# A change to a kernel

A Trainium2 kernel in raw Bass. Each change is traced through the code before it is run; then its result is given, and at the end why.

## The inputs

From the reference program:

~~~python
kernel_name = 'mk_perceiver_d2_seqx_r4_3369b1'
~~~

The reference program's inputs, by name, type and shape:

~~~text
x: float32 [2, 256, 256]
ctx_768: float32 [2, 4096, 192]
L0_xattn_Wq: float32 [256, 1024]
L0_xattn_Wk: float32 [192, 1024]
L0_xattn_Wv: float32 [192, 1024]
L0_xattn_Wo: float32 [1024, 256]
L0_xattn_bo: float32 [256]
L0_xattn_q_down: float32 [256, 32]
L0_xattn_q_up: float32 [32, 1024]
L0_xattn_q_alpha: float32 [1]
L0_xattn_k_down: float32 [192, 32]
L0_xattn_k_up: float32 [32, 1024]
L0_xattn_k_alpha: float32 [1]
L0_xattn_v_down: float32 [192, 32]
L0_xattn_v_up: float32 [32, 1024]
L0_xattn_v_alpha: float32 [1]
L0_xattn_o_down: float32 [1024, 32]
L0_xattn_o_up: float32 [32, 256]
L0_xattn_o_alpha: float32 [1]
L0_xattn_Wk_ipa: float32 [192, 1024]
L0_xattn_Wv_ipa: float32 [192, 1024]
L0_attn_W_in: float32 [1288, 256]
L0_attn_b_in: float32 [1288]
L0_attn_conv_w: float32 [768, 4]
L0_attn_conv_b: float32 [768]
L0_attn_dt_bias: float32 [8]
L0_attn_A_log: float32 [8]
L0_attn_D: float32 [8]
L0_attn_norm_w: float32 [512]
L0_attn_W_out: float32 [256, 512]
L0_attn_b_out: float32 [256]
L0_ffn_gate_w: float32 [8, 256]
L0_ffn_w_gate: float32 [8, 128, 256]
L0_ffn_w_up: float32 [8, 128, 256]
L0_ffn_w_down: float32 [8, 256, 128]
L1_xattn_Wq: float32 [256, 256]
L1_xattn_bq: float32 [256]
L1_xattn_Wk: float32 [192, 256]
L1_xattn_bk: float32 [256]
L1_xattn_Wv: float32 [192, 256]
L1_xattn_bv: float32 [256]
L1_xattn_Wo: float32 [256, 256]
L1_xattn_bo: float32 [256]
L1_xattn_ln_gamma: float32 [256]
L1_xattn_ln_beta: float32 [256]
L1_attn_w_q: float32 [256, 256]
L1_attn_w_k: float32 [256, 256]
L1_attn_w_v: float32 [256, 256]
L1_attn_w_o: float32 [256, 256]
L1_ffn_gate_w: float32 [8, 256]
L1_ffn_beta: float32 [8]
L1_ffn_gate_proj_w: float32 [8, 256, 512]
L1_ffn_up_proj_w: float32 [8, 256, 512]
L1_ffn_down_proj_w: float32 [8, 512, 256]
L1_ffn_shared_gate_w: float32 [1, 256, 512]
L1_ffn_shared_up_w: float32 [1, 256, 512]
L1_ffn_shared_down_w: float32 [1, 512, 256]
~~~

## The kernel

This version passes the check below. Parts that the changes do not touch are left out, as marked.

~~~python
from contextlib import ExitStack
import numpy as np
import concourse.bass as bass
from concourse import mybir
from concourse.alu_op_type import AluOpType as ALU
F32 = mybir.dt.float32
F32R = mybir.dt.float32r
U32 = mybir.dt.uint32
ACT = mybir.ActivationFunctionType
AX = mybir.AxisListType.X
P = 128
B = 2
L = 256
D = 256
T = B * L
TT = T // P
DC = D // P
CD = 192
CB = CD - P
N = 4096
KT = N // P
# ... lines 22 to 29 left out
        self.ones = self.sbuf(ctx, "ones", [P, P])
        self.psum = ctx.enter_context(nc.psum_tensor("psum_banks", [P, 8, BANK], F32))
        self.context_parts = nc.dram_tensor("ctx_parts", (B, 3, P, N), F32, kind="Internal").ap()
    def sbuf(self, ctx, name, shape, dtype=F32, side=None):
        return ctx.enter_context(self.nc.sbuf_tensor(self.unused(name), shape, dtype, side=side or "left"))
    def sem(self, ctx, name, lasting=False):
        semaphore = (self.program if lasting else ctx).enter_context(self.nc.semaphore(self.unused(name)))
        if not lasting:
            assert semaphore.num not in self.counted, "a semaphore that hasn't been cleared since its last use"
            self.counted.add(semaphore.num)
        return semaphore
# ... lines 41 to 46 left out
            def _(pool):
                for first, last in zip(firsts, lasts):
                    pool.sem_clear(range(first, last + 1))
# ... lines 50 to 62 left out
            def _(sp):
                sp.dma_start(core.x[:, :, :],
                             core.args["x"].rearrange("b (t p) d -> p (b t) d", p=P)).then_inc(x_in, 16)
                start_large(sp)
                sp.wait_ge(x_in, 16)
            @block.scalar
            def _(act):
                start_small(act)
            @block.gpsimd
            def _(pool):
                pool.memset(core.ident[:, :], 0.0).then_inc(zeroed, 1)
                pool.memset(core.ones[:, :], 1.0)
                pool.wait_ge(zeroed, 1)
                pool.affine_select(out=core.ident[:, :], in_=core.ident[:, :], compare_op=ALU.not_equal, fill=1.0,
                                   base=0, pattern=[[-1, P]], channel_multiplier=1)
def layernorm_transposed(core, xnT, tag, meanwhile=None, rows=None):
    nc, psum = core.nc, core.psum
# ... lines 80 to 94 left out
            def _(sp):
                if meanwhile:
                    meanwhile(sp)
# ... lines 98 to 114 left out
            def _(act):
                act.wait_ge(has_moments, TT + 1)
                act.activation(std[:, :], moments[:, :, 1], ACT.Sqrt, bias=eps[:, :]).then_inc(has_std, 1)
                act.wait_ge(transposed, TT)
                act.activation(xnT[:, 0, :], psum[:, 0, :], ACT.Copy)
# ... lines 120 to 130 left out
QUADS = H0 // 4
RANK = 32
IPA = 4
SCALE0 = HD0 ** -0.5
CHUNK = 512
CHUNKS = N // CHUNK
STEPS = KT // 2
# ... lines 138 to 170 left out
    nc, psum = core.nc, core.psum
# ... lines 172 to 185 left out
            def _(sp):
                for i, w in enumerate((wk, wv)):
                    sp.wait_ge(lo_ready, 2 * i + 2)
                    sp.dma_start(w_parts[i], w[:, :, :].bitcast(F32)).then_inc(parts_stored, 16)
# ... lines 190 to 228 left out
            def _(act):
                for j, n in enumerate("kv"):
                    out = wk if n == "k" else wv
                    for c in range(2):
                        act.wait_ge(summed, 4 * j + 2 * c + 2)
                        act.activation(out[:, 2 * c, :], raw[n][:, c, :], ACT.Copy).then_inc(hi_ready, 1)
def l0_queries(core, wq, xnT, qT, last, tokens):
    nc, psum = core.nc, core.psum
# ... lines 237 to 241 left out
            def _(sp):
                for dst, src in last.pairs:
                    sp.dma_start(dst, src).then_inc(last.arrived, 16)
                for step in range(tokens.SLOTS):
                    tokens.start(sp, step)
# ... lines 247 to 256 left out
            def _(dve):
                for j in range(PAIRS):
                    dve.wait_ge(q_done, j + 1)
                    dve.tensor_copy(qT[:, j, :], psum[:, j % 4, :]).then_inc(q_kept, 1)
# ... lines 261 to 271 left out
        at = quad % QUADS * QW0
        sp.dma_start(self.wv_q[:, :, :].bitcast(F32), self.w_parts[1, :, :, at:at + QW0]).then_inc(self.wv_in, 16)
def own_half(chunk, parity):
    rows = slice(CB, P) if parity == 0 else slice(0, CB)
# ... lines 276 to 285 left out
    s.arrived = core.sem(ctx, "ipa_in")
    return s
def l0_last_weights_and_context(core, last, qT, p_ipaT, parts_stored, first_w, tokens, started, cA_hi, cA_lo, cB):
    nc, psum = core.nc, core.psum
    HK = H0 * IPA
    G, SLOTS, STEPS_C = tokens.G, tokens.SLOTS, tokens.STEPS
# ... lines 292 to 305 left out
        k_done = core.sem(ctx, "k_ipa_done")
        k_ready = core.sem(ctx, "k_ipa_ready")
        sT_done = core.sem(ctx, "sT_ipa_done")
        sT_kept = core.sem(ctx, "sT_ipa_kept")
        s_done = core.sem(ctx, "s_ipa_done")
# ... lines 311 to 330 left out
            def _(pool):
                pool.memset(k_block[:, :, :, :], 0.0).then_inc(consts, 1)
# ... lines 333 to 467 left out
class ContextLoads:
    G = 4
    SLOTS = 4
    STEPS = KT // G
    def __init__(self, core, ctx, b):
        self.core, self.b = core, b
        self.tok = core.sbuf(ctx, f"ctx_tok_b{b}", [P, self.SLOTS, self.G, 2 * P])
        self.arrived = [core.sem(ctx, f"ctx_arrived{i}_b{b}") for i in range(self.SLOTS)]
    def start(self, sp, step):
        rows = slice(step * self.G * P, (step + 1) * self.G * P)
        slot = step % self.SLOTS
# ... lines 479 to 524 left out
def l0_attention(core, keep, late, first_w, cA_hi, cA_lo, cB, qT, p_ipaT):
    nc, psum = core.nc, core.psum
    QW = 4 * HD0
# ... lines 528 to 530 left out
    SLOTS = 4
# ... lines 532 to 543 left out
        keys = core.sbuf(ctx, "keys", [P, 2, 2, N], F32R)
        values = core.sbuf(ctx, "values", [P, KT, QW])
# ... lines 546 to 552 left out
        probs = core.sbuf(ctx, "probs", [P, SLOTS, 2, 2, L])
        sums = core.sbuf(ctx, "sums", [P, 2, 2, L])
        raw = core.sbuf(ctx, "raw_out", [P, 2, L])
        sem = lambda n: core.sem(ctx, n)
# ... lines 557 to 559 left out
        k_done, v_done = sem("k_done"), sem("v_done")
        k_hi = sem("k_hi")
        k_lo = sem("k_lo")
        v_kept = sem("v_kept")
# ... lines 564 to 572 left out
        s_done = sem("scores_done")
        p_ready = sem("probs_ready")
        pv_done = sem("pv_done")
# ... lines 576 to 1097 left out
        cA_hi = core.sbuf(late, "cA_hi", [P, N], F32R, side="right")
        cA_lo = core.sbuf(late, "cA_lo", [P, N], F32R, side="right")
        cB = core.sbuf(late, "cB", [P, N], F32R, side="right")
# ... lines 1101 to 1117 left out
XT = DIN // P
CT = XT + 2
# ... lines 1120 to 1124 left out
    nc, psum = core.nc, core.psum
    with ExitStack() as ctx:
        turned = core.sem(ctx, tag + "_w_turned")
        kept = [core.sem(ctx, f"{tag}_w_kept{i}") for i in range(2)]
# ... lines 1129 to 1139 left out
            def _(act):
                for i, (src, dst) in enumerate(items):
                    if i % 2 == 0:
                        rows, cols = src.shape
                        act.wait_ge(turned, i + 1)
                        act.activation(dst, psum[0:cols, i % 8, 0:rows], ACT.Copy).then_inc(kept[0], 1)
            @block.vector
            def _(dve):
                for i, (src, dst) in enumerate(items):
                    if i % 2 == 1:
                        rows, cols = src.shape
                        dve.wait_ge(turned, i + 1)
                        dve.tensor_copy(dst, psum[0:cols, i % 8, 0:rows]).then_inc(kept[1], 1)
# ... lines 1153 to 1155 left out
    arrived = [core.sem(ctx, f"{tag}_arrived{i}", lasting=True) for i in range(2)]
# ... lines 1157 to 1162 left out
        def _(sp):
            start(sp, 0)
        @block.scalar
        def _(act):
            start(act, 1)
# ... lines 1168 to 1171 left out
        def _(sp):
            for semaphore, count in loads:
                sp.wait_ge(semaphore, count)
# ... lines 1175 to 1177 left out
    nc, psum = core.nc, core.psum
# ... lines 1179 to 1197 left out
            def _(pool):
                pool.memset(xpad[:, :, :, 0:TAPS - 1], 0.0).then_inc(padded, 1)
# ... lines 1200 to 1263 left out
    nc, psum = core.nc, core.psum
# ... lines 1265 to 1348 left out
            def _(act):
                for u in range(UNITS):
                    act.wait_ge(gap_ready, 2 * u + 2)
                    if u >= 2:
                        act.wait_ge(mix_ready, u - 1)
                    act.activation(decay[:, u % 2, :], gap[:, u % 2, :], ACT.Exp).then_inc(decay_ready, 1)
# ... lines 1355 to 1381 left out
    nc, psum = core.nc, core.psum
    with ExitStack() as ctx:
        sq = core.sbuf(ctx, "y_squared", [P, XT, T])
# ... lines 1385 to 1388 left out
        squared = core.sem(ctx, "y_squared_ready")
# ... lines 1390 to 1397 left out
            def _(pool):
                pool.memset(eps[:, :], SSM_EPS).then_inc(biased, 1)
                for c in range(1, XT, 2):
                    pool.tensor_tensor(s.y[:, c, :], s.y[:, c, :], s.z[:, c, :], ALU.mult).then_inc(gated, 1)
                pool.tensor_tensor(core.x[:, :, :], core.x[:, :, :], s.b_out[:, None, :].to_broadcast([P, TT, D]),
                                   ALU.add).then_inc(biased, 1)
# ... lines 1404 to 1458 left out
    s.arrived = core.sem(ctx, "ssm_arrived", lasting=True)
# ... lines 1460 to 1501 left out
    s.bias = core.sbuf(ctx, tag + "_beta", [P, EX])
    s.arrived = core.sem(ctx, tag + "_gate_in")
# ... lines 1504 to 1510 left out
def route(core, xnT, w, beta, top, weight, tag, sort=None):
    nc, psum = core.nc, core.psum
    with ExitStack() as ctx:
        gate, bias, gate_in, loads = w.gate, w.bias, w.arrived, w.loads
# ... lines 1515 to 1519 left out
        index = core.sbuf(ctx, tag + "_index", [P, TT, 8], U32)
# ... lines 1521 to 1536 left out
            def _(pool):
                pool.iota(number[:, :], pattern=[[1, EX]], base=0, channel_multiplier=0,
                          allow_small_or_imprecise_dtypes=True).then_inc(numbered, 1)
                if sort is not None:
                    sort_constants(pool, sort, numbered)
# ... lines 1542 to 1555 left out
            def _(act):
                act.wait_ge(logit_ready, 1)
                act.activation(e[:, :, :], logit[:, :, :], ACT.Exp, scale=-1.0).then_inc(exp_ready, 1)
# ... lines 1559 to 1616 left out
    s.arrived = core.sem(ctx, "l1w_first_arrived", lasting=True)
# ... lines 1618 to 1625 left out
    nc, psum, a = core.nc, core.psum, core.args
# ... lines 1627 to 1655 left out
                def _(sp):
                    for dst, src in w_l1.pairs:
                        sp.dma_start(dst, src).then_inc(w_l1.arrived, 16)
# ... lines 1659 to 1696 left out
                def _(act):
                    for e in range(EX):
                        act.wait_ge(gate_done, e + 1)
                        if e >= 2:
                            act.wait_ge(hidden_ready, e - 1)
                        act.activation(act_gate[:, e % 2, :], psum[:, 2, :], ACT.Silu).then_inc(silu_ready, 1)
# ... lines 1703 to 1726 left out
MT = M1 // P
# ... lines 1728 to 1731 left out
RAW_SLOTS = 3
# ... lines 1733 to 1744 left out
    s.arrived = [core.sem(ctx, f"moe1_w_arrived{i}", lasting=True) for i in range(RAW_SLOTS)]
# ... lines 1746 to 1759 left out
    s.before = core.sbuf(ctx, "tokens_before", [P, P])
# ... lines 1761 to 1768 left out
    s.slot = core.sbuf(ctx, "choice_slot", [P, CHOICES], U32)
# ... lines 1770 to 1784 left out
def l1_mixture(core, s):
    nc, psum, a = core.nc, core.psum, core.args
    with ExitStack() as ctx:
# ... lines 1788 to 1793 left out
        w_gu, wd, arrived = s.w_gu, s.wd, s.arrived
# ... lines 1795 to 1809 left out
        sem = lambda n: core.sem(ctx, "moe1_" + n)
# ... lines 1811 to 1823 left out
        routed, _ = routed_weights(core)
# ... lines 1825 to 1840 left out
        with nc.Block() as block:
# ... lines 1842 to 2090 left out
            def _(pool):
                def split_down(lot):
                    slot, raw = lot % 2, lot % RAW_SLOTS
# ... lines 2094 to 2110 left out
H1, HD1 = 16, 16
GROUP = 4
GROUPS = H1 // GROUP
GD = GROUP * HD1
VW = HD1 + 1
HEAD_PAIRS = H1 // 2
SCALE1 = HD1 ** -0.5
NORM_EPS = 1e-12
def l1x_queries(core, s, first):
    nc, psum = core.nc, core.psum
    with ExitStack() as ctx:
# ... lines 2122 to 2124 left out
        sq = core.sbuf(ctx, "q1_squared", [P, TT, D])
        ss = core.sbuf(ctx, "q1_sum_squares", [P, TT])
        norm = core.sbuf(ctx, "q1_norm", [P, TT])
# ... lines 2128 to 2132 left out
        squared = core.sem(ctx, "q1_ss_ready")
# ... lines 2134 to 2141 left out
            def _(sp):
                for c in range(C_SLOTS):
                    load_context_parts(sp, core, 0, s.c, c)
                sp.wait_ge(s.arrived, 16 * len(s.pairs))
# ... lines 2146 to 2160 left out
            def _(pool):
                pool.memset(qn[:, :, :, 3, :], 0.0).then_inc(padded, 1)
# ... lines 2163 to 2197 left out
def l1x_weights(core, s, first):
    nc = core.nc
    with ExitStack() as ctx:
        raw = first.raw
        hi = core.sem(ctx, "wkv1_hi")
        with nc.Block() as block:
            @block.sync
            def _(sp):
                with nc.allow_non_contiguous_dma(reason="vectors of a few hundred elements as columns"):
                    for dst, src in s.pairs:
                        sp.dma_start(dst, src).then_inc(s.arrived, 16)
            @block.scalar
            def _(act):
                act.wait_ge(first.arrived, 16 * len(first.pairs))
                for c in range(2):
                    act.activation(s.wkv[:, 2 * c, :], raw[:, c, :, :].rearrange("p k n -> p (k n)"),
                                   ACT.Copy).then_inc(hi, 1)
            @block.vector
            def _(dve):
                for c in range(2):
                    dve.wait_ge(hi, c + 1)
                    dve.tensor_tensor(s.wkv[:, 2 * c + 1, :], raw[:, c, :, :].rearrange("p k n -> p (k n)"),
                                      s.wkv[:, 2 * c, :].bitcast(F32), ALU.subtract)
C_SLOTS = 3
C_PARTS_AT = 210912
def context_part_buffers(core, ctx):
    c = Tiles()
    c.parts = core.nc.alloc_sbuf_tensor_at(core.unused("c1_parts"), [P, 3, C_SLOTS, CHUNK], F32R, offset=C_PARTS_AT)
    c.arrived = [[core.sem(ctx, f"c1_arrived{i}_b{b}") for i in range(C_SLOTS)] for b in range(B)]
    return c
def load_context_parts(sp, core, b, c, n):
# ... lines 2229 to 2240 stand in the diff
        sem = lambda n: core.sem(ctx, n)
        k_done = sem("k1_done")
        k_hi = sem("k1_hi")
        k_lo = sem("k1_lo")
        squared = sem("k1_squared_ready")
        v_done = sem("v1_done")
        v_kept = sem("v1_kept")
        n_done = sem("k1_norms_done")
        n_read = sem("k1_norms_read")
        n_step = sem("k1_norm_step")
        pairs_padded = sem("k_pairs_padded")
        sq_summed = sem("k1_squares_summed")
# ... lines 2253 to 2284 stand in the diff
                                             start=n == 0, stop=n == len(passes) - 1)
                        last.then_inc(k_done, 1)
                def project_values(c, slot):
                    for half in range(2):
                        pe.wait_ge(v_kept, c * 2 + half + 1)
                        for j in range(2):
                            g = 2 * half + j
                            for n, (part, operand) in enumerate(passes):
                                last = pe.matmul(psum[:, 4 + half, j * D:(j + 1) * D], operand[:, slot, g * P:(g + 1) * P],
                                                 s.wkv[:, part, D:2 * D], start=n == 0, stop=n == len(passes) - 1)
                        last.then_inc(v_done, 1)
                def sum_squares(c):
                    pe.wait_ge(sq_summed, c + 1)
                    pe.wait_ge(n_read, c + 1)
# ... lines 2299 to 2301 left out
                    last.then_inc(n_done, 1)
                pe.sem_inc(n_done, 1)
                for c in range(CHUNKS):
                    project_keys(c, c % SLOTS)
                    if c >= 1:
                        sum_squares(c - 1)
                    project_values(c, c % SLOTS)
                sum_squares(CHUNKS - 1)
            @block.scalar
# ... lines 2311 to 2324 stand in the diff
                        keys_hi(c, d)
                    for d in range(2):
                        squares(c, d)
                act.wait_ge(n_read, CHUNKS + 2)
# ... lines 2329 to 2354 stand in the diff
                for c in range(CHUNKS):
                    for d in range(2):
# ... lines 2357 to 2382 stand in the diff
        sem = lambda n: core.sem(ctx, n)
        s_done = sem("scores1_done")
        p_ready = sem("probs1_ready")
        pv_done = sem("pv1_done")
        kept = sem("o1_kept")
# ... lines 2388 to 2405 stand in the diff
                    kt = step % KT
                    act.wait_ge(s_done, step + 1)
                    if step >= PROB_SLOTS:
                        act.wait_ge(pv_done, step - PROB_SLOTS + 1)
                    bank = 2 + 2 * (step % 3)
                    act.activation(probs[:, step % PROB_SLOTS, :, :], psum[:, bank:bank + 2, :].rearrange("p t (a q) -> p (t a) q", q=L),
                                   ACT.Exp, scale=inv_norm[:, kt:kt + 1]).then_inc(p_ready, 1)
# ... lines 2413 to 2442 stand in the diff
                    if step + 2 < STEPS1:
                        scores(step + 2)
                    weigh(step)
def l1x_output(core, s, w_self, w_mixture):
    nc, psum = core.nc, core.psum
    with ExitStack() as ctx:
        inv = core.sbuf(ctx, "o1_inv", [P, TT, H1])
        o = core.sbuf(ctx, "o1", [P, TT, D])
# ... lines 2451 to 2457 left out
        sem = lambda n: core.sem(ctx, n)
# ... lines 2459 to 2461 left out
        with nc.Block() as block:
            @block.sync
            def _(sp):
                for dst, src in w_self.pairs:
                    sp.dma_start(dst, src).then_inc(w_self.arrived, 16)
                _, shared = routed_weights(core)
                fetch_expert(w_mixture, sp, 0, shared, 0)
                clear_slots(w_mixture, sp)
            @block.gpsimd
            def _(pool):
                pool.memset(w_mixture.zeros[:, :], 0.0).then_inc(w_mixture.zeros_ready, 1)
                pool.memset(eps[:, :], LN_EPS).then_inc(qp_biased, 1)
                pool.tensor_tensor(s.Qp[:, :, :], s.Qp[:, :, :], s.bo[:, None, :].to_broadcast([P, TT, D]),
                                   ALU.add).then_inc(qp_biased, 1)
# ... lines 2476 to 2529 left out
            def _(act):
                act.wait_ge(chain, 3 * TT)
                act.wait_ge(qp_biased, 1)
                act.activation(std[:, :], moments[:, :, 1], ACT.Sqrt, bias=eps[:, :]).then_inc(std_ready, 1)
def l1_cross_attention(core, ctx, first):
    s = Tiles()
    s.Qp = core.sbuf(ctx, "Qp", [P, TT, D])
    s.q_parts = core.sbuf(ctx, "q1_parts_turned", [P, HEAD_PAIRS, T], F32R)
    s.wkv = core.sbuf(ctx, "wkv1", [P, SPLITS, 2 * D], F32R)
    s.bk = core.sbuf(ctx, "bk1", [P, DC])
    s.bv = core.sbuf(ctx, "bv1", [P, D])
# ... lines 2541 to 2543 left out
    s.wo = core.sbuf(ctx, "wo1", [P, DC, D])
    s.o_raw = core.sbuf(ctx, "o_raw1", [P, GROUPS, T])
    a = core.args
    s.arrived = core.sem(ctx, "l1w_arrived", lasting=True)
    s.pairs = [(s.bk[:, :], columns(a["L1_xattn_bk"])),
               (s.bv[:, :], broadcast_rows(a["L1_xattn_bv"], P)),
               (s.bo[:, :], broadcast_rows(a["L1_xattn_bo"], P)),
               (s.gamma[:, :], broadcast_rows(a["L1_xattn_ln_gamma"], P)),
# ... lines 2552 to 2570 stand in the diff
def l1_self_attention_weights(core, ctx):
    a, s = core.args, Tiles()
    s.cos = core.sbuf(ctx, "rope_cos_t", [P, 2, HD1])
    s.sin = core.sbuf(ctx, "rope_sin_t", [P, 2, HD1])
    s.raw = core.sbuf(ctx, "self_raw", [P, 4, DC, D])
    s.arrived = core.sem(ctx, "self_w_arrived", lasting=True)
    s.pairs = [(s.raw[:, i, :, :], a[f"L1_attn_w_{n}"].rearrange("(c p) n -> p c n", p=P)) for i, n in enumerate("qkvo")]
    s.pairs += [(s.cos[:, :, :], a["rope_cos"].rearrange("(t p) d -> p t d", p=P)),
                (s.sin[:, :, :], a["rope_sin"].rearrange("(t p) d -> p t d", p=P))]
    s.loads = [(s.arrived, 16 * len(s.pairs))]
    return s
def l1_self_attention(core, s):
    nc, psum = core.nc, core.psum
    with ExitStack() as ctx:
# ... lines 2585 to 2599 left out
        with ExitStack() as mid:
# ... lines 2601 to 2603 left out
            parts = core.sbuf(mid, "qk_self_parts", [P, TT, 2, H1, 4, HD1])
            sem = lambda n: core.sem(mid, n)
            qk_done, v_done, rotated, summed, v_kept = (sem(n) for n in ("qk_done", "vself_done", "qk_rotated_step", "qk_summed", "v_self_kept"))
            hi_ready, hi_spread, lo_ready, padded = (sem(n) for n in ("qk_self_hi_ready", "qk_self_hi_spread", "qk_self_lo_ready", "qk_self_padded"))
            turned, kept = sem("qk_self_turned"), [sem("qk_self_kept_act"), sem("qk_self_kept_dve")]
# ... lines 2609 to 2614 left out
            with nc.Block() as block:
# ... lines 2616 to 2675 left out
                def _(dve):
# ... lines 2677 to 2688 left out
                    def split(t):
                        whole = qk[:, t, :].rearrange("p (h d) -> p h d", d=HD1)
# ... lines 2691 to 2706 left out
        QT = L // P
# ... lines 2708 to 2711 left out
        probs = core.sbuf(ctx, "self_probs", [P, 4, GROUP, L])
        neg_max = core.sbuf(ctx, "self_neg_max", [P, TT, HEAD_PAIRS, 2])
        neg_turned = core.sbuf(ctx, "self_neg_max_turned", [H1, T], F32R)
        o_raw = core.sbuf(ctx, "self_o_raw", [P, GROUPS, T])
# ... lines 2716 to 2718 left out
        sem = lambda n: core.sem(ctx, n)
        s_done, max_ready, neg_ready, p_ready, pv_done, kept, inv_ready, o_ready, back, o_turned, oT_ready, y_done = (
# ... lines 2721 to 2724 left out
        SLOTS = 3
        def bank_of(i):
            return 2 + 2 * (i % SLOTS)
        with nc.Block() as block:
# ... lines 2729 to 2737 left out
            def _(pe):
                def scores(i):
                    item, bank = items[i], bank_of(i)
                    if i >= SLOTS:
                        other = items[i - SLOTS]
# ... lines 2743 to 2749 left out
                    else:
                        kind, b, x, y = item
                        g, at = (y, x) if kind == "top" else (x, y)
                        if kind == "exp":
                            pe.wait_ge(neg_in[b], 16 * HEAD_PAIRS)
                        tile, whole = slice(b * L + at * P, b * L + (at + 1) * P), slice(b * L, (b + 1) * L)
# ... lines 2756 to 2847 left out
        stored = core.sem(ctx, "stored")
        with nc.Block() as block:
            @block.sync
            def _(sp):
                sp.dma_start(out.rearrange("b (t p) d -> p (b t) d", p=P), core.x[:, :, :]).then_inc(stored, 16)
                sp.wait_ge(stored, 16)
def perceiver(nc, args, out):
    with ExitStack() as ctx:
        core = Core(nc, ctx, args)
# ... lines 2857 to 2882 left out
    for name, value in {**inputs, "rope_cos": cos, "rope_sin": sin}.items():
        value = np.ascontiguousarray(value)
# ... lines 2885 to 2890 left out
~~~

## The check

Each version is built for the chip and then run in the instruction-level simulator with its race detector on. The run must end, and the outputs must be finite and agree with the reference within bounds. A version can fail by a data race, a semaphore race, a deadlock, NaN or inf, wrong values, a read of memory that it has not written, or a refusal by the build. The simulator fills memory that was never written with NaN and refuses most reads of bytes that still belong to an earlier tile.

## Change 1, to the kernel above

~~~diff
--- before.py
+++ after.py
@@ -2229,12 +2229,25 @@
     for i in range(3):
         sp.dma_start(c.parts[:, i, n % C_SLOTS, :].bitcast(F32),
                      core.context_parts[b, i, :, n * CHUNK:(n + 1) * CHUNK]).then_inc(c.arrived[b][n % C_SLOTS], 16)
-def l1x_keys_values(core, b, s, keys, values, inv_norm, k_ready):
+K_SLOTS = 2
+def keep_values_half(dve, core, s, b, c, half, bank, v_done, v_kept):
+    dve.wait_ge(v_done, c * 2 + half + 1)
+    for j in range(2):
+        last = dve.tensor_tensor(
+            s.values[b][:, :, bass.ds(c * 4 + 2 * half + j, 1), :, 0:HD1].rearrange("p g a h d -> p (g a) h d"),
+            core.psum[:, bank, j * D:(j + 1) * D].rearrange("p (g h d) -> p g h d", h=GROUP, d=HD1),
+            s.bv[:, :].rearrange("p (g h d) -> p g h d", h=GROUP, d=HD1), ALU.add)
+    last.then_inc(v_kept, 1)
+def store_keys(sp, s, b, c, stored):
+    sp.dma_start(s.k_parts[b, :, :, :, c * CHUNK:(c + 1) * CHUNK].rearrange("a d p n -> p a d n"),
+                 s.k_staged[:, c % K_SLOTS, :, :, :].bitcast(F32)).then_inc(stored[c % K_SLOTS], 16)
+def l1x_keys_values(core, s, inv_norm, k_ready, stored):
     nc, psum = core.nc, core.psum
     G = 4
     SLOTS = C_SLOTS
+    staged = s.k_staged
     cA_hi, cA_lo, cB = (s.c.parts[:, i, :, :] for i in range(3))
-    arrived = s.c.arrived[b]
+    arrived = s.c.arrived[0]
     with ExitStack() as ctx:
         sq = core.sbuf(ctx, "k1_squared", [P, 2, CHUNK])
         norm = core.sbuf(ctx, "k1_norm", [P, KT])
@@ -2253,32 +2266,34 @@
         with nc.Block() as block:
             @block.gpsimd
             def _(pool):
-                pool.memset(values[:, :, :, :, HD1], 1.0)
-                pool.memset(s.values_flat[:, GROUPS * KT * GROUP * VW:], 0.0)
-                if b == 0:
-                    for half in range(2):
-                        pool.memset(s.k_pairs[:, half, :, :].bitcast(F32), 0.0).then_inc(pairs_padded, 1)
+                for b in range(B):
+                    pool.memset(s.values[b][:, :, :, :, HD1], 1.0)
+                    pool.memset(s.values_flat[b][:, GROUPS * KT * GROUP * VW:], 0.0)
+                for half in range(2):
+                    pool.memset(s.k_pairs[:, half, :, :].bitcast(F32), 0.0).then_inc(pairs_padded, 1)
                 for c in range(CHUNKS):
                     pool.wait_ge(squared, c * 2 + 4)
                     pool.tensor_tensor(sq[:, 0, :], sq[:, 0, :], sq[:, 1, :], ALU.add).then_inc(sq_summed, 1)
             @block.sync
             def _(sp):
-                for c in range(SLOTS, CHUNKS):
-                    sp.wait_ge(v_done, 2 * (c - SLOTS + 1))
-                    load_context_parts(sp, core, b, s.c, c)
-                    if c == CHUNKS // 2 + 2:
-                        if b == 0:
-                            sp.wait_ge(pairs_padded, 2)
-                        sp.wait_ge(k_hi, CHUNKS * 2)
-                        sp.wait_ge(k_lo, CHUNKS * 2 + 4)
-                        load_key_pairs(sp, s, keys, 0, 0, k_ready)
+                for c in range(CHUNKS):
+                    sp.wait_ge(k_lo, 2 * c + 4)
+                    store_keys(sp, s, 0, c, stored)
+                    if c + SLOTS < CHUNKS:
+                        sp.wait_ge(v_done, 2 * (c + 1))
+                        load_context_parts(sp, core, 0, s.c, c + SLOTS)
+                    if c == CHUNKS // 2:
+                        sp.wait_ge(pairs_padded, 2)
+                        for slot in range(K_SLOTS):
+                            sp.wait_ge(stored[slot], CHUNKS // 2 // K_SLOTS * 16)
+                        load_key_pairs(sp, s, 0, 0, 0, k_ready)
             @block.tensor
             def _(pe):
                 passes = ((0, cA_hi), (1, cA_hi), (0, cA_lo), (2, cB), (3, cB))
                 def project_keys(c, slot):
                     pe.wait_ge(arrived[slot], (c // SLOTS + 1) * 48)
                     for d in range(2):
-                        pe.wait_ge(k_lo, c * 4 + 2 * d + 2)
+                        pe.wait_ge(k_lo, c * 2 + d + 1)
                         pe.wait_ge(squared, c * 2 + d + 1)
                         for n, (part, operand) in enumerate(passes):
                             last = pe.matmul(psum[:, 2 + d, :], s.wkv[:, part, d * P:(d + 1) * P], operand[:, slot, :],
@@ -2311,14 +2326,14 @@
             def _(act):
                 act.sem_inc(squared, 2)
                 def keys_hi(c, d):
+                    if c >= K_SLOTS:
+                        act.wait_ge(stored[c % K_SLOTS], c // K_SLOTS * 16)
                     act.wait_ge(k_done, c * 2 + d + 1)
-                    for half in range(2):
-                        rows = slice(GD * half, GD * (half + 1))
-                        act.activation(keys[rows, 2 * d + half, bass.ds(c * CHUNK, CHUNK)], psum[rows, 2 + d, :],
-                                       ACT.Identity, bias=s.bk[rows, d:d + 1]).then_inc(k_hi, 1)
+                    act.activation(staged[:, c % K_SLOTS, 0, d, :], psum[:, 2 + d, :], ACT.Identity,
+                                   bias=s.bk[:, d:d + 1]).then_inc(k_hi, 1)
                 def squares(c, d):
                     act.wait_ge(n_done, c + 1)
-                    act.wait_ge(k_lo, c * 4 + 2 * d + 6)
+                    act.wait_ge(k_lo, c * 2 + d + 3)
                     act.activation(sq[:, d, :], psum[:, 2 + d, :], ACT.Square, bias=s.bk[:, d:d + 1]).then_inc(squared, 1)
                 for c in range(CHUNKS):
                     for d in range(2):
@@ -2329,26 +2344,14 @@
                 act.activation(norm[:, :], inv_norm[:, :], ACT.Sqrt).then_inc(n_step, 1)
             @block.vector
             def _(dve):
-                dve.sem_inc(k_lo, 4)
+                dve.sem_inc(k_lo, 2)
                 dve.sem_inc(v_kept, 2)
                 dve.sem_inc(n_read, 2)
                 def keys_lo(c, d):
-                    for half in range(2):
-                        rows, other = slice(GD * half, GD * (half + 1)), slice(GD * (1 - half), GD * (2 - half))
-                        dve.wait_ge(k_hi, c * 4 + 2 * d + half + 1)
-                        cols = bass.ds(c * CHUNK, CHUNK)
-                        dve.scalar_tensor_tensor(keys[other, 2 * d + half, cols], psum[rows, 2 + d, :],
-                                                 s.bk[rows, d:d + 1], keys[rows, 2 * d + half, cols].bitcast(F32),
-                                                 ALU.add, ALU.subtract).then_inc(k_lo, 1)
-                def keep_values(c):
-                    for half in range(2):
-                        dve.wait_ge(v_done, c * 2 + half + 1)
-                        for j in range(2):
-                            last = dve.tensor_tensor(
-                                values[:, :, bass.ds(c * G + 2 * half + j, 1), :, 0:HD1].rearrange("p g a h d -> p (g a) h d"),
-                                psum[:, 4 + half, j * D:(j + 1) * D].rearrange("p (g h d) -> p g h d", h=GROUP, d=HD1),
-                                s.bv[:, :].rearrange("p (g h d) -> p g h d", h=GROUP, d=HD1), ALU.add)
-                        last.then_inc(v_kept, 1)
+                    dve.wait_ge(k_hi, c * 2 + d + 1)
+                    dve.scalar_tensor_tensor(staged[:, c % K_SLOTS, 1, d, :], psum[:, 2 + d, :], s.bk[:, d:d + 1],
+                                             staged[:, c % K_SLOTS, 0, d, :].bitcast(F32), ALU.add,
+                                             ALU.subtract).then_inc(k_lo, 1)
                 def keep_norms(c):
                     dve.wait_ge(n_done, c + 2)
                     dve.tensor_copy(inv_norm[:, bass.ds(c * G, G)], psum[:, 6 + c % 2, 0:G]).then_inc(n_read, 1)
@@ -2357,26 +2360,240 @@
                         keys_lo(c, d)
                     if c >= 1:
                         keep_norms(c - 1)
-                    keep_values(c)
+                    for half in range(2):
+                        keep_values_half(dve, core, s, 0, c, half, 4 + half, v_done, v_kept)
                 keep_norms(CHUNKS - 1)
                 dve.wait_ge(n_step, 1)
                 dve.tensor_scalar(norm[:, :], norm[:, :], NORM_EPS, None, ALU.max).then_inc(n_step, 1)
                 dve.wait_ge(n_step, 2)
                 dve.reciprocal(inv_norm[:, :], norm[:, :])
 HT = KT // 2
-PAIR_COPIES = 3 * GROUP
-def load_key_pairs(sp, s, keys, g, half, k_ready):
+PAIR_COPIES = 2 * 3
+HALVES = 2 * GROUPS
+STEPS1 = GROUPS * KT
+def load_key_pairs(sp, s, b, g, half, k_ready):
     cols = slice(half * HT * P, (half + 1) * HT * P)
+    for r in range(2):
+        for i, part in enumerate((0, 1, 0)):
+            to = GD * r + HD1 * i
+            rows = s.k_parts[b, part, g // 2, GD * (g % 2):GD * (g % 2 + 1), cols]
+            sp.dma_start(s.k_pairs[to:to + HD1, half, :, :].bitcast(F32),
+                         rows.rearrange("(t r w) n -> r w t n", r=2, w=HD1)[r, :, :, :]).then_inc(k_ready[half], 16)
+def score_products(pe, core, s, b, step, bank):
+    g, kt = step // KT, step % KT
+    half, at = kt // HT, kt % HT * P
+    for pair in range(2):
+        for h in range(2):
+            rows = slice(GD * h, GD * (h + 1))
+            last = pe.matmul(core.psum[:, bank + h, pair * L:(pair + 1) * L], s.k_pairs[rows, half, pair, at:at + P],
+                             s.q_parts[rows, 2 * g + pair, b * L:(b + 1) * L], start=True, stop=True)
+    return last
+def weigh_products(pe, core, s, b, step, probs):
+    g, kt = step // KT, step % KT
     for r in range(GROUP):
-        hi, lo = GD * (g % 2) + HD1 * r, GD * (1 - g % 2) + HD1 * r
-        for i, row in enumerate((hi, lo, hi)):
-            to = GD * (r % 2) + HD1 * i
-            sp.dma_start(s.k_pairs[to:to + HD1, half, r // 2, :].bitcast(F32),
-                         keys[row:row + HD1, g, cols].bitcast(F32)).then_inc(k_ready[half], 16)
-def l1x_attention(core, b, s, keys, inv_norm, k_ready):
+        at = ((g * KT + kt) * GROUP + r) * VW
+        last = pe.matmul(core.psum[32 * r:32 * r + 32, g % 2, 0:L], s.values_flat[b][:, at:at + 32],
+                         probs[:, r % 2 * 2 + r // 2, :], start=kt == 0, stop=kt == KT - 1, tile_position=(0, 32 * r))
+    return last
+KV_FROM, KV_TO = 6, 123
+KEY_PASSES = 5
+KV_TILES = ("key0", "key1", "norm", "value0", "value1")
+PIECES_OF_TILE = {"key0": 5, "key1": 5, "norm": 4, "value0": 10, "value1": 10}
+PIECE_COST = {"key0": 18, "key1": 18, "norm": 18, "value0": 10, "value1": 10}
+def next_row_pieces():
+    pieces = []
+    for c in range(CHUNKS + 1):
+        for kind in KV_TILES:
+            if (kind == "norm" and c >= 1) or (kind != "norm" and c < CHUNKS):
+                pieces += [(kind, c - (kind == "norm"), n) for n in range(PIECES_OF_TILE[kind])]
+    whole = sum(PIECE_COST[kind] for kind, c, n in pieces)
+    of_step = {step: [] for step in range(STEPS1)}
+    spent = 0
+    for piece in pieces:
+        of_step[KV_FROM + spent * (KV_TO - KV_FROM) // whole].append(piece)
+        spent += PIECE_COST[piece[0]]
+    return of_step
+def kv_bank(kind, c):
+    return 6 + (5 * (c + (kind == "norm")) + KV_TILES.index(kind)) % 2
+def l1x_attention_and_next_keys(core, s, inv_norm, k_ready, stored):
     nc, psum = core.nc, core.psum
-    HALVES = 2 * GROUPS
-    STEPS1 = GROUPS * KT
+    G = 4
+    SLOTS = C_SLOTS
+    staged = s.k_staged
+    cA_hi, cA_lo, cB = (s.c.parts[:, i, :, :] for i in range(3))
+    arrived = s.c.arrived[1]
+    pieces = next_row_pieces()
+    last_step = {(kind, c): step for step in pieces for kind, c, n in pieces[step]}
+    with ExitStack() as ctx:
+        PROB_SLOTS = 3
+        probs = core.sbuf(ctx, "probs1", [P, PROB_SLOTS, GROUP, L])
+        sq = core.sbuf(ctx, "k1_squared", [P, 2, 2, CHUNK])
+        norm = core.sbuf(ctx, "k1_norm", [P, KT])
+        sem = lambda n: core.sem(ctx, n)
+        s_done = sem("scores1_done")
+        p_ready = sem("probs1_ready")
+        pv_done = sem("pv1_done")
+        kept = sem("o1_kept")
+        k_done = sem("next_k1_done")
+        k_hi = sem("next_k1_hi")
+        k_lo = sem("next_k1_lo")
+        squared = sem("next_k1_squared_ready")
+        sq_summed = sem("next_k1_squares_summed")
+        v_done = sem("next_v1_done")
+        v_kept = sem("next_v1_kept")
+        n_done = sem("next_k1_norms_done")
+        n_read = sem("next_k1_norms_read")
+        n_step = sem("next_k1_norm_step")
+        with nc.Block() as block:
+            @block.sync
+            def _(sp):
+                for c in range(SLOTS):
+                    load_context_parts(sp, core, 1, s.c, c)
+                for slot in range(K_SLOTS):
+                    sp.wait_ge(stored[0][slot], CHUNKS // K_SLOTS * 16)
+                load_key_pairs(sp, s, 0, 0, 1, k_ready[0])
+                for n in range(HALVES):
+                    sp.wait_ge(k_lo, 2 * n + 2)
+                    store_keys(sp, s, 1, n, stored[1])
+                    if n + SLOTS < CHUNKS:
+                        sp.wait_ge(v_done, 2 * n + 2)
+                        load_context_parts(sp, core, 1, s.c, n + SLOTS)
+                    sp.wait_ge(pv_done, (n + 1) * HT)
+                    if n + 2 < HALVES:
+                        load_key_pairs(sp, s, 0, (n + 2) // 2, n % 2, k_ready[0])
+                    else:
+                        for slot in range(K_SLOTS):
+                            sp.wait_ge(stored[1][slot], CHUNKS // 2 // K_SLOTS * (n % 2 + 1) * 16)
+                        load_key_pairs(sp, s, 1, 0, n % 2, k_ready[1])
+            @block.gpsimd
+            def _(pool):
+                for c in range(CHUNKS):
+                    pool.wait_ge(squared, c * 2 + 2)
+                    pool.tensor_tensor(sq[:, c % 2, 0, :], sq[:, c % 2, 0, :], sq[:, c % 2, 1, :],
+                                       ALU.add).then_inc(sq_summed, 1)
+            @block.vector
+            def _(dve):
+                def keep_keys(c, d):
+                    kept_hi, kept_lo = (staged[:, c % K_SLOTS, part, d, :] for part in range(2))
+                    bank = kv_bank(f"key{d}", c)
+                    if c >= K_SLOTS:
+                        dve.wait_ge(stored[1][c % K_SLOTS], c // K_SLOTS * 16)
+                    dve.wait_ge(k_done, c * 2 + d + 1)
+                    dve.tensor_scalar(kept_hi, psum[:, bank, :], s.bk[:, d:d + 1], None, ALU.add).then_inc(k_hi, 1)
+                    dve.wait_ge(k_hi, c * 2 + d + 1)
+                    dve.scalar_tensor_tensor(kept_lo, psum[:, bank, :], s.bk[:, d:d + 1], kept_hi.bitcast(F32), ALU.add,
+                                             ALU.subtract).then_inc(k_lo, 1)
+                def keep_norms(c):
+                    dve.wait_ge(n_done, c + 1)
+                    dve.tensor_copy(inv_norm[1][:, bass.ds(c * G, G)], psum[:, kv_bank("norm", c), 0:G]).then_inc(n_read, 1)
+                def keep_output(g):
+                    dve.wait_ge(pv_done, (g + 1) * KT)
+                    dve.tensor_copy(s.o_raw[:, g, 0:L], psum[:, g % 2, 0:L]).then_inc(kept, 1)
+                for c in range(CHUNKS):
+                    for d in range(2):
+                        keep_keys(c, d)
+                    if c >= 1:
+                        keep_norms(c - 1)
+                    for half in range(2):
+                        keep_values_half(dve, core, s, 1, c, half, kv_bank(f"value{half}", c), v_done, v_kept)
+                    if c % 2 == 1 and c < CHUNKS - 1:
+                        keep_output(c // 2)
+                keep_norms(CHUNKS - 1)
+                dve.wait_ge(n_step, 1)
+                dve.tensor_scalar(norm[:, :], norm[:, :], NORM_EPS, None, ALU.max).then_inc(n_step, 1)
+                dve.wait_ge(n_step, 2)
+                dve.reciprocal(inv_norm[1][:, :], norm[:, :])
+                keep_output(GROUPS - 1)
+            @block.scalar
+            def _(act):
+                def weights(step):
+                    act.wait_ge(s_done, step + 1)
+                    if step >= PROB_SLOTS:
+                        act.wait_ge(pv_done, step - PROB_SLOTS + 1)
+                    bank = 2 + 2 * (step % 2)
+                    act.activation(probs[:, step % PROB_SLOTS, :, :], psum[:, bank:bank + 2, :].rearrange("p t (a q) -> p (t a) q", q=L),
+                                   ACT.Exp, scale=inv_norm[0][:, step % KT:step % KT + 1]).then_inc(p_ready, 1)
+                def squares(c, d):
+                    if c >= 2:
+                        act.wait_ge(n_done, c - 1)
+                    act.wait_ge(k_lo, c * 2 + d + 1)
+                    act.activation(sq[:, c % 2, d, :], psum[:, kv_bank(f"key{d}", c), :], ACT.Square,
+                                   bias=s.bk[:, d:d + 1]).then_inc(squared, 1)
+                for step in range(STEPS1):
+                    weights(step)
+                    for c in range(CHUNKS):
+                        for d in range(2):
+                            if step == last_step[f"key{d}", c] + 3:
+                                squares(c, d)
+                act.wait_ge(n_read, CHUNKS)
+                act.activation(norm[:, :], inv_norm[1][:, :], ACT.Sqrt).then_inc(n_step, 1)
+            @block.tensor
+            def _(pe):
+                passes = ((0, cA_hi), (1, cA_hi), (0, cA_lo), (2, cB), (3, cB))
+                def scores(step):
+                    if step % KT % HT == 0:
+                        pe.wait_ge(k_ready[0][step % KT // HT], (step // KT + 1) * PAIR_COPIES * 16)
+                    if step >= 2:
+                        pe.wait_ge(p_ready, step - 1)
+                    score_products(pe, core, s, 0, step, 2 + 2 * (step % 2)).then_inc(s_done, 1)
+                def weigh(step):
+                    pe.wait_ge(p_ready, step + 1)
+                    if step % KT == 0 and step >= 2 * KT:
+                        pe.wait_ge(kept, step // KT - 1)
+                    weigh_products(pe, core, s, 0, step, probs[:, step % PROB_SLOTS, :, :]).then_inc(pv_done, 1)
+                def project_keys(c, d, n):
+                    part, operand = passes[n]
+                    if n == 0 and d == 0:
+                        pe.wait_ge(arrived[c % SLOTS], (c // SLOTS + 1) * 48)
+                    if n == 0 and c >= 1:
+                        pe.wait_ge(v_kept, 2 * c - 1 + d)
+                    out = pe.matmul(psum[:, kv_bank(f"key{d}", c), :], s.wkv[:, part, d * P:(d + 1) * P],
+                                    operand[:, c % SLOTS, :], start=n == 0, stop=n == KEY_PASSES - 1)
+                    if n == KEY_PASSES - 1:
+                        out.then_inc(k_done, 1)
+                def sum_squares(c, n):
+                    if n == 0:
+                        pe.wait_ge(sq_summed, c + 1)
+                        if c < CHUNKS - 1:
+                            pe.wait_ge(k_lo, 2 * c + 3)
+                            pe.wait_ge(squared, 2 * c + 3)
+                        else:
+                            pe.wait_ge(v_kept, 2 * c + 1)
+                    out = pe.matmul(psum[:, kv_bank("norm", c), n:n + 1], sq[:, c % 2, 0, n * P:(n + 1) * P],
+                                    core.ones[:, 0:1], start=True, stop=True)
+                    if n == G - 1:
+                        out.then_inc(n_done, 1)
+                def project_values(c, half, n):
+                    j, (part, operand) = n // KEY_PASSES, passes[n % KEY_PASSES]
+                    g = 2 * half + j
+                    if n == 0 and (half == 0 or c == 0):
+                        pe.wait_ge(k_lo, 2 * c + 2 - half)
+                        pe.wait_ge(squared, 2 * c + 2 - half)
+                    elif n == 0:
+                        pe.wait_ge(n_read, c)
+                    out = pe.matmul(psum[:, kv_bank(f"value{half}", c), j * D:(j + 1) * D],
+                                    operand[:, c % SLOTS, g * P:(g + 1) * P], s.wkv[:, part, D:2 * D],
+                                    start=n % KEY_PASSES == 0, stop=n % KEY_PASSES == KEY_PASSES - 1)
+                    if n == 2 * KEY_PASSES - 1:
+                        out.then_inc(v_done, 1)
+                def project(piece):
+                    kind, c, n = piece
+                    if kind in ("key0", "key1"):
+                        project_keys(c, int(kind == "key1"), n)
+                    if kind == "norm":
+                        sum_squares(c, n)
+                    if kind in ("value0", "value1"):
+                        project_values(c, int(kind == "value1"), n)
+                scores(0)
+                scores(1)
+                for step in range(STEPS1):
+                    if step + 2 < STEPS1:
+                        scores(step + 2)
+                    weigh(step)
+                    for piece in pieces[step]:
+                        project(piece)
+def l1x_attention(core, s, inv_norm, k_ready):
+    nc, psum = core.nc, core.psum
     with ExitStack() as ctx:
         PROB_SLOTS = 3
         probs = core.sbuf(ctx, "probs1", [P, PROB_SLOTS, GROUP, L])
@@ -2388,18 +2605,14 @@
         with nc.Block() as block:
             @block.sync
             def _(sp):
-                for n in range(1, HALVES):
-                    if n >= 2:
-                        sp.wait_ge(pv_done, (n - 1) * HT)
-                    load_key_pairs(sp, s, keys, n // 2, n % 2, k_ready)
-                    if n == 1 and b + 1 < B:
-                        for c in range(C_SLOTS):
-                            load_context_parts(sp, core, b + 1, s.c, c)
+                for n in range(2, HALVES):
+                    sp.wait_ge(pv_done, (n - 1) * HT)
+                    load_key_pairs(sp, s, 1, n // 2, n % 2, k_ready)
             @block.vector
             def _(dve):
                 for g in range(GROUPS):
                     dve.wait_ge(pv_done, (g + 1) * KT)
-                    dve.tensor_copy(s.o_raw[:, g, b * L:(b + 1) * L], psum[:, g % 2, 0:L]).then_inc(kept, 1)
+                    dve.tensor_copy(s.o_raw[:, g, L:2 * L], psum[:, g % 2, 0:L]).then_inc(kept, 1)
             @block.scalar
             def _(act):
                 for step in range(STEPS1):
@@ -2413,30 +2626,16 @@
             @block.tensor
             def _(pe):
                 def scores(step):
-                    g, kt = step // KT, step % KT
-                    half, at = kt // HT, kt % HT * P
-                    if kt % HT == 0:
-                        pe.wait_ge(k_ready[half], (g + 1) * PAIR_COPIES * 16)
+                    if step % KT % HT == 0:
+                        pe.wait_ge(k_ready[step % KT // HT], (step // KT + 1) * PAIR_COPIES * 16)
                     if step >= 3:
                         pe.wait_ge(p_ready, step - 2)
-                    for pair in range(2):
-                        for h in range(2):
-                            rows = slice(GD * h, GD * (h + 1))
-                            last = pe.matmul(psum[:, 2 + 2 * (step % 3) + h, pair * L:(pair + 1) * L],
-                                             s.k_pairs[rows, half, pair, at:at + P],
-                                             s.q_parts[rows, 2 * g + pair, b * L:(b + 1) * L], start=True, stop=True)
-                    last.then_inc(s_done, 1)
+                    score_products(pe, core, s, 1, step, 2 + 2 * (step % 3)).then_inc(s_done, 1)
                 def weigh(step):
-                    g, kt = step // KT, step % KT
                     pe.wait_ge(p_ready, step + 1)
-                    if kt == 0 and g >= 2:
-                        pe.wait_ge(kept, g - 1)
-                    for r in range(GROUP):
-                        at = ((g * KT + kt) * GROUP + r) * VW
-                        last = pe.matmul(psum[32 * r:32 * r + 32, g % 2, 0:L], s.values_flat[:, at:at + 32],
-                                         probs[:, step % PROB_SLOTS, r % 2 * 2 + r // 2, :], start=kt == 0, stop=kt == KT - 1,
-                                         tile_position=(0, 32 * r))
-                    last.then_inc(pv_done, 1)
+                    if step % KT == 0 and step >= 2 * KT:
+                        pe.wait_ge(kept, step // KT - 1)
+                    weigh_products(pe, core, s, 1, step, probs[:, step % PROB_SLOTS, :, :]).then_inc(pv_done, 1)
                 scores(0)
                 scores(1)
                 for step in range(STEPS1):
@@ -2552,19 +2751,21 @@
                (s.beta[:, :], broadcast_rows(a["L1_xattn_ln_beta"], P)),
                (s.wo[:, :, :], a["L1_xattn_Wo"].rearrange("(c p) n -> p c n", p=P))]
     s.c = context_part_buffers(core, ctx)
+    s.k_parts = core.nc.dram_tensor("k1_parts", (B, 2, DC, P, N), F32, kind="Internal").ap()
     l1x_weights(core, s, first)
     l1x_queries(core, s, first)
     with ExitStack() as big:
-        keys = core.sbuf(big, "keys1", [P, GROUPS, N], F32R)
-        s.values_flat = core.sbuf(big, "values1", [P, GROUPS * KT * GROUP * VW + 16])
-        values = s.values_flat[:, 0:GROUPS * KT * GROUP * VW].rearrange("p (g k h d) -> p g k h d", g=GROUPS, k=KT, h=GROUP)
-        inv_norm = core.sbuf(big, "k1_inv_norm", [P, KT])
+        s.k_staged = core.sbuf(big, "keys1_staged", [P, K_SLOTS, 2, DC, CHUNK], F32R)
+        s.values_flat = [core.sbuf(big, f"values1_b{b}", [P, GROUPS * KT * GROUP * VW + 16]) for b in range(B)]
+        s.values = [flat[:, 0:GROUPS * KT * GROUP * VW].rearrange("p (g k h d) -> p g k h d", g=GROUPS, k=KT, h=GROUP)
+                    for flat in s.values_flat]
+        inv_norm = [core.sbuf(big, f"k1_inv_norm_b{b}", [P, KT]) for b in range(B)]
         s.k_pairs = core.sbuf(big, "k_pairs", [P, 2, 2, N // 2], F32R)
-        for b in range(B):
-            with ExitStack() as each:
-                k_ready = [core.sem(each, f"k_pairs_ready{half}_b{b}") for half in range(2)]
-                l1x_keys_values(core, b, s, keys, values, inv_norm, k_ready)
-                l1x_attention(core, b, s, keys, inv_norm, k_ready)
+        k_ready = [[core.sem(big, f"k_pairs_ready{half}_b{b}") for half in range(2)] for b in range(B)]
+        stored = [[core.sem(big, f"k_parts_stored{slot}_b{b}") for slot in range(K_SLOTS)] for b in range(B)]
+        l1x_keys_values(core, s, inv_norm[0], k_ready[0], stored[0])
+        l1x_attention_and_next_keys(core, s, inv_norm, k_ready, stored)
+        l1x_attention(core, s, inv_norm[1], k_ready[1])
     later = l1_self_attention_weights(core, ctx), l1_mixture_weights(core, ctx)
     l1x_output(core, s, *later)
     return later
~~~

### Trace

1. Hunks in order.
 - `store_keys` and `keep_values_half` are new, and `l1x_keys_values` loses `b`. Keys go to `s.k_staged` (2 slots) and on to DRAM `k_parts`; `k_lo` counts by 2 per chunk instead of 4.
 - The pool memset covers both rows. The sync loop stores each chunk, reloads parts and issues the first `load_key_pairs`.
 - Scalar and vector write `staged`.
 - `load_key_pairs` reads DRAM with 6 copies. `score_products`, `weigh_products`, `next_row_pieces` and `kv_bank` are new.
 - `l1x_attention_and_next_keys` is new: row 0 attention in banks 0-5, row 1 projections in banks 6-7.
 - `l1x_attention` handles row 1 only. The last hunk changes the allocations and puts `k_ready` and `stored` in `big`.

2. Space. Before: keys 65536 + values 34880 + norm 128 + pairs 32768 = 133312, plus probs 12288 = 145600. After: 16384 + 69760 + 256 + 32768 = 119168, plus probs 12288, sq 8192 and norm 128 = 139776. The peak falls, so this is no threat.

3. First block, `k_lo`. The initial value is 2. `project_keys(c, d)` waits 2c+d+1, which is `keys_lo(c-1, d)`; at c=0 it is 1 or 2, already met. `squares` waits 2c+d+3, its own lo. Sync waits 2c+4, both halves of chunk c. For c=2, `keys_hi` waits `stored[0]` >= 16, the store of chunk 0; for c=7, `stored[1]` >= 48, the stores of chunks 1, 3 and 5. Each store on a slot is issued only after the previous one was waited for, so the counts cannot mix.

4. First pair load. At c=4 sync waits both `stored` >= 32, meaning chunks 0-3, columns 0-2047, exactly half 0. Six copies give 96 = `PAIR_COPIES * 16`. The layout `(t r w)` with r=2, w=16 gives row 32t+16r+w, going to pair t at row 64r+16i. This equals the old head 2t+r. The shapes are [16, 2, 2048] on both sides.

5. Does anything protect `staged` across the blocks? Chunks 6 and 7 of row 0 are stored at the end of block one, and only sync waits on `stored[0]` >= 64. In block two `keep_keys` waits only `if c >= K_SLOTS`. Its chain for c=0 is `k_done` >= 1, from a projection that waits `arrived[0]` >= 48. Those loads are issued before sync's `stored[0]` waits, and the Trainium skill's DMA page says that the same queue does not order completions. Whether the block end drains DMAs is not in the printed lines. This is a possible race, in practice long finished by step 6.

6. Banks 6 and 7 in block two. Tile 5c+index alternates banks. key0(c) waits `v_kept` 2c-1 (value0 of c-1), and key1(c) waits 2c. norm(c-1) waits `k_lo` and `squared` at 2c+1, which is key0(c). value0(c) waits 2c+2 on both, which is key1(c). value1(c) waits `n_read` >= c, or for c=0 waits 1 on both, since tile 2 is missing. The last norm waits `v_kept` 15. Every bank is handed over correctly and no collision is seen.

7. Can those waits be met, given that the tensor queue also carries the scores? The costs are keys 2·5·18 = 180, norm 4·18 = 72 and values 2·10·10 = 200, so whole = 8·452 = 3616, spread over 117 steps from step 6.
 Middle trip, c=6: key0 starts at spent 2640. Its last piece, 2712, gives 6+87 = 93. The last key1 piece, 2802, gives 6+90 = 96. norm(5) starts at 2820, giving 6+91 = 97. value0 starts at 2892, giving 6+93 = 99.
 `squares(6, 1)` runs after `weights(99)`, which waits `s_done` >= 100. At step 99 `scores(101)` is already issued, so it is met.
 The rule from this: with tensor stuck in the pieces of step S, scores through S+2 are issued, so scalar can get through `weights(S+2)` and no further.

8. First trip, c=0, where no norm stands between key1 and value0. key0 has spent 0, 18, 36, 54, 72; key1 has 90, 108, 126, 144, 162. 162·117 = 18954, and 18954 // 3616 = 5, so step 11. value0(0, n=0) has spent 180: 180·117 = 21060, and 21060 // 3616 = 5, also step 11. So `last_step["key1", 0]` = 11, and value0's first piece is issued in the same step.

9. The wait there is `if n == 0 and (half == 0 or c == 0)`, then `pe.wait_ge(squared, 2 * c + 2 - half)`, which is `squared` >= 2. Who raises it? Only `squares(c, d)` on scalar; this block has no `sem_inc(squared, ...)`, unlike the first one. The second increment is `squares(0, 1)`, placed at `step == last_step[f"key{d}", c] + 3`, step 14, after `weights(14)`.

10. `weights(14)` begins with `act.wait_ge(s_done, 15)`. The fifteenth increment is `scores(14)`, which tensor issues in step 12 through `scores(step + 2)`. Tensor is inside the pieces of step 11 and has issued only scores 0-13, so `s_done` stops at 14. Scalar is in order, so `squares(0, 1)` cannot pass `weights(14)`. `squares(0, 0)` does run: the last key0 piece, 72, gives 8424 // 3616 = 2, so step 8, and it follows `weights(11)`. `squared` therefore stays at 1. Tensor waits for 2, scalar waits for 15: a cycle.

11. Could queue behaviour break the cycle? The skill's tensor page says that only weight loads are pulled ahead and that matmuls stay in program order. `scores(14)` sits behind the blocked wait, so no.

12. Remaining places. Sync at n=0 is waiting `v_done` >= 2, downstream of the cycle. Its later trips would suffice: the load for n=1 comes after values(1), about step 33, and is needed at step 46. `keep_output(2)` waits `pv_done` 96, before the norm(5) wait at step 97. The loads for row 1 wait 32 and 64 on `stored[1]`, the right chunks.

13. Weighing. The cycle at step 11 of the combined block holds on every schedule, because its numbers are fixed at build time. The staging overlap of step 5 comes earlier but is only a doubt that rests on unseen block behaviour. The forecast is a hang, with tensor on `squared` >= 2 and scalar on `s_done` >= 15.

Verdict before the run: it deadlocks (chance of passing: 3 in 100).

### Result

The version deadlocked.

~~~text
DeadlockException: Deadlock detected!
simulate(): machine quiescent with 60 timeline(s) still parked — deadlock:
  core 0 I-16081: parked on SemWait { wait: SyncWait { sync_type: semaphore, id: 174, ant_name: Some("next_v1_done"), wait_mode: sem_ge_imm, wait_value: Some(2), wait_reg: None }, receive_overhead_ns: 0 }
  core 0 I-16177: parked on SemWait { wait: SyncWait { sync_type: semaphore, id: 177, ant_name: Some("next_k1_squared_ready"), wait_mode: sem_ge_imm, wait_value: Some(2), wait_reg: None }, receive_overhead_ns: 35 }
  core 0 I-16203: parked on SemWait { wait: SyncWait { sync_type: semaphore, id: 174, ant_name: Some("next_v1_done"), wait_mode: sem_ge_imm, wait_value: Some(1), wait_reg: None }, receive_overhead_ns: 7 }
[cut]
~~~

## Trying a fix

Steps 8-10 found it: `next_k1_squared_ready` >= 2 is tensor at `value0`, chunk 0; `next_v1_done` >= 2 and >= 1 are sync and vector behind it. The cut hides scalar. `squares(0, 1)` must follow at latest `weights(13)`; one step earlier suffices and keeps the bank guard.

~~~diff
--- before.py
+++ after.py
@@ -2524,5 +2524,5 @@
                     for c in range(CHUNKS):
                         for d in range(2):
-                            if step == last_step[f"key{d}", c] + 3:
+                            if step == last_step[f"key{d}", c] + 2:
                                 squares(c, d)
                 act.wait_ge(n_read, CHUNKS)
~~~

`squares(0, 1)` now follows `weights(13)`, whose score is issued in step 11 before the blocked piece. The tight place is chunk 6: `squares(6, 0)` moves to step 95, and vector first needs `pv_done` 96; `weights(95)` already precedes it, so that holds, while an offset of 1 would hang. Row 1's first loads follow the last stores' reads in each ring, which covers the staging reuse if both use all engines. A hidden fault elsewhere remains possible. Chance of passing: 85 in 100.

The patched version passed the check.

The run confirms that an offset of 2 frees the first chunk and that no second fault stops the check; it was not run on a chip. This cures the fault and adds no wait, but `squares(6, 0)` cannot stand one step earlier. "is tensor at `value0`" reads too much into the message: `pool.wait_ge(squared, c * 2 + 2)` also gives 2. That 1 would hang follows from the code; no run tried it.

## Why change 1 failed

The rule comes from the code and in-order queues: with tensor held in step S, scalar passes at most `weights(S + 2)`, so squares that a piece of step S needs may stand no later than that. Before the change the projections had a block without scores, `squares` was tied to no score step, and `act.sem_inc(squared, 2)` met the waits of `project_keys` on `squared` for the first chunk. A chip would hang too: the Trainium skill's tensor page keeps matmuls in program order and its PSUM page calls the scalar queue strict FIFO.

The trace in hindsight. The forecast was right, and by the real cause. Steps 8 to 10 decided it and hold. Scalar's wait for 15 is derived from the code; the printed part of the message does not show it.

Step 5's doubt about `staged` can be settled without the block's end. The stores read 128 partitions and the row 1 loads write 128, so both spread over all 16 engines on sync's queue. In one ring a later packet's write comes after an earlier packet's read. The full count on `arrived[0]` therefore puts the last stores' reads of `staged` before the first `keep_keys`. The patched version leaves those lines alone and the check reported no race.

To carry over. When one in-order queue interleaves two streams and another queue's work is pinned to step numbers, compute for every chunk, above all for the first, where a tile kind is missing, the step of each wait and the step of its increment. Confirm that the second queue can reach that increment with what the first has already issued.
